# A change to a kernel

A Trainium2 kernel in raw Bass. Each change is traced through the code before it is run; then its result is given, and at the end why.

## The inputs

The reference program's inputs, by name, type and shape:

~~~text
dense_ctx: float32 [512, 16]
ids: int32 [512, 8]
tbl_0: float32 [1250, 1024]
tbl_1: float32 [1250, 1024]
tbl_2: float32 [1250, 1024]
tbl_3: float32 [1250, 1024]
tbl_4: float32 [1000, 1024]
tbl_5: float32 [12500, 1024]
tbl_6: float32 [1250, 1024]
tbl_7: float32 [1000, 1024]
W_top1: float32 [1040, 512]
b_top1: float32 [512]
W_top2: float32 [512, 256]
b_top2: float32 [256]
W_top3: float32 [256, 1]
L0_rec_Wn1: float32 [1024, 1024]
L0_rec_bn1: float32 [1024]
L0_rec_Wn2: float32 [1024, 1024]
L0_rec_bn2: float32 [1024]
L0_rec_Wa1: float32 [2048, 1024]
L0_rec_ba1: float32 [1024]
L0_rec_Wa2: float32 [1024, 1024]
L0_rec_ba2: float32 [1024]
L0_rec_Wo1: float32 [2048, 1024]
L0_rec_bo1: float32 [1024]
L0_rec_Wo2: float32 [1024, 1024]
L0_rec_bo2: float32 [1024]
L0_rec_not_idx: int32 [2]
L0_rec_and_pairs: int32 [2, 2]
L0_rec_or_pairs: int32 [1, 2]
~~~

## The kernel

This version passes the check below. Parts that the changes do not touch are left out, as marked.

~~~python
from contextlib import ExitStack
import concourse.bass as bass
from concourse import mybir
FP32 = mybir.dt.float32
FP32R = mybir.dt.float32r
INT32 = mybir.dt.int32
ALU = mybir.AluOpType
ACT = mybir.ActivationFunctionType
AX = mybir.AxisListType
P = 128
B = 512
F = 8
H = 1024
KT = H // P
Q = 4
QC = H // Q
GROUPS = B // 32
BT = B // P
D1, D2, DENSE = 512, 256, 16
DG = 32
TOP1_PIECES = D1 // P
SLOTS = 8
PAIR_SLOTS = SLOTS - 2
SLOT_BUF = [0, 1, 4, 5, 6, 7, 6, 7]
T0_BUF, T1_BUF = 0, 1
ROW_BUF, SETUP_BUF = 2, 7
V_BUF, Z_BUF, TOP_BUF, LAST_BUF = 4, 5, 6, 7
BN1, BN2, BA1, BO1, BA2, BO2, BT1, BT2, W3 = 0, 8, 16, 24, 32, 40, 48, 52, 54
COLS = 56
C_ROW4, C_ROW, C_FIELD, C_BUF = 0, 8, 16, 24
CONSTS = 32
I_TILE, I_PICK, I_GROUP = 0, BT * F, BT * F + SLOTS
INTS = I_GROUP + GROUPS * F
P1, P2, Q5, Q6, Q7, P4, Q3 = range(7)
ORDER = [(P1, P2, Q5, Q6, Q7, P4, Q3), (P1, P2, Q5, Q3, Q6, Q7, P4), (P1, P2, Q5, Q6, Q7, P4, Q3)]
BANK_A, BANK_B = 4, 0
IDLE_PRODUCTS = 18
def bank_of(m):
    return (m + 4) % 8
STAGE_ENTRY = [0, 7, 14]
STAGE_HALVES = [1, 1, 2]
OZ, Z, TOP = 28, 32, 40
ENTRIES = 42
QUARTERS_OF = [4] * OZ + [8] * (Z - OZ) + [4] * (ENTRIES - Z)
Z_PARTS = [(6, 0, 0), (6, 1, 0), (7, 0, 0), (7, 1, 0), (7, 1, 1), (7, 0, 1), (6, 1, 1), (6, 0, 1)]
KEPT_X = (Z + 4, Z + 5)
def x_slot(e):
    return 4 * (e % 2) if e < Z + 4 else 4 * ((e + 1) % 2)
FIRST = [sum(QUARTERS_OF[:e]) for e in range(ENTRIES + 1)]
QUARTERS = FIRST[ENTRIES]
PIECES = QUARTERS // 2 + 1
DENSE_K = 8 * KT + TOP1_PIECES
def half_batch(i):
    return slice(256 * i, 256 * i + 256)
def stage_of(e):
    return 0 if e < 7 else 1 if e < 14 else 2
def product_of(e):
    s = stage_of(e)
    return ORDER[s][(e - STAGE_ENTRY[s]) // STAGE_HALVES[s]]
def half_of(e):
    s = stage_of(e)
    return (e - STAGE_ENTRY[s]) % STAGE_HALVES[s]
def last_half(e):
    return half_of(e) == STAGE_HALVES[stage_of(e)] - 1
def entry_of(s, j, half=0):
    return STAGE_ENTRY[s] + ORDER[s].index(j) * STAGE_HALVES[s] + half
def matrix_of(e):
    return stage_of(e) + half_of(e)
LOADED = {P1: (0, 0), P2: (1, 0), Q7: (0, 1), Q3: (1, 1)}
ADDED = {Q5: (0, 1), Q6: (1, 1), Q7: (1, 1), P4: (1, 0)}
R_SLOT = 4
R_PIECES = [2 * e + h for s in range(3) for j in ORDER[s] if j in (P2, Q7, Q3) for half in range(STAGE_HALVES[s])
            for e in [entry_of(s, j, half)] for h in range(2)]
def raw_slot(n):
    if n >= 2 * OZ:
        return (n - 2 * OZ) % 7
    if n in R_PIECES:
        return R_SLOT + R_PIECES.index(n) % 3
    s, half = stage_of(n // 2), half_of(n // 2)
    if s == 0 and product_of(n // 2) in (Q6, P4):
        return 2 + n % 2
    return 2 * (half if s == 2 else s) + n % 2
RAW_LOADED, W_SUMMED = {}, {}
# ... lines 84 to 92 left out
def x_done(e, kk):
    return x0_done(1, 2 * e + kk) if e < 2 else 8 + 2 * (e - 2 - sum(e >= i for i in KEPT_X)) + kk + 1
def x0_done(h, pair):
    return 4 * h + pair + 1
KEPT = [{P1: "C11", P2: "C22", Q6: "C12", Q7: "C22"}, {P1: "C11", Q5: "C22", Q6: "C12"},
        {P1: "C11", Q6: "C12", Q7: "C22"}]
COMBINED = [{P2: ("C11", 9, 10), Q7: ("C22", 2, 3), Q3: ("C12", 1, 1)},
# ... lines 100 to 102 left out
def kept_count(s, j, m):
    return 4 * (sum(len(KEPT[i]) for i in range(s)) + list(KEPT[s]).index(j)) + m + 1
def ev_count(s, which, m):
    return 12 * s + 4 * [c for c, _, _ in COMBINED[s].values()].index(which) + m + 1
def combined_in(t, step):
    found = []
    for e in range(OZ):
        if last_half(e):
            s, j = stage_of(e), product_of(e)
            for m in range(4):
                if j in COMBINED[s] and FIRST[e] + m + COMBINED[s][j][1 + step] == t:
                    found.append((s, j, m))
    return found
SUMS_AT = {
    (0, S1, 0): (4, 5), (0, S2, 0): (7, 8), (0, S3, 0): (11, 12), (0, S4, 0): (14, 15),
    (1, S1, 0): (28, 29), (1, S3, 0): (30, 31), (1, S2, 0): (32, 33), (1, S4, 0): (34, 36),
    (2, S1, 0): (65, 67), (2, S1, 1): (68, 71), (2, S3, 0): (72, 74), (2, S2, 0): (75, 76),
    (2, S3, 1): (76, 77), (2, S2, 1): (79, 80), (2, S4, 0): (81, 82), (2, S4, 1): (83, 84),
}
SUMS = sorted((t, key, i) for key, at in SUMS_AT.items() for i, t in enumerate(at))
SUM_COUNT = {(*key, i): n + 1 for n, (t, key, i) in enumerate(SUMS)}
SPLIT_AT = {1: (2, 3), 2: (2, 3), 13: (2, 3), TOP: (0, 1)}
TURNS_AT = {1: (3, 4), 2: (13, 15, 17, 19), 3: (22, 23, 25, 27), 4: (35, 37, 39, 41),
            5: (55, 56, 59, 60), 6: (95, 99, 103, 107), 7: (111, 112, 117, 119)}
def sum_done(s, which, half, kk):
    return max(SUM_COUNT[s, which, half, i] for i in range(2)) if s == 0 else SUM_COUNT[s, which, half, kk]
def dlrm_tower(nc, table, ints, weights, cols, consts, identity, dense_t, w_dense, out, zero_row):
    table_quarters = table.rearrange("v (q c) -> (v q) c", q=Q)
    with ExitStack() as ctx:
        def sb(name, shape, dt):
            return ctx.enter_context(nc.sbuf_tensor(name, shape, dt))
        def sem(name):
            return ctx.enter_context(nc.semaphore(name))
        XR = sb("XR", [P, 8, KT, B], FP32)
        XO = sb("XO", [P, 8, 2, B], FP32R)
        WO = sb("WO", [P, 2, 2, 1024], FP32R)
        WR = sb("WR", [P, 7, 1024], FP32)
        ident = sb("ident", [P, P], FP32R)
        col = sb("col", [P, COLS], FP32)
        rows0 = sb("rows0", [P, 2, BT], INT32)
        rows = sb("rows", [P, SLOTS - 1, GROUPS], INT32)
        rows_rest = sb("rows_rest", [P, BT, F], INT32)
        tab = sb("tab", [P, 8], INT32)
        inv = sb("inv", [P, 1], FP32)
        wti = sb("wti", [P, 2], FP32)
        final_bias = sb("final_bias", [P, KT], FP32)
        PS = ctx.enter_context(nc.psum_tensor("PS", [P, KT, B], FP32))
        XO_f = XO[:, :, :, :].rearrange("p k s b -> p k s b")
        WO_t = WO[:, :, :, :].rearrange("p r s (m k c) -> p r s m k c", m=2, k=4)
        def flat(buf):
            return XR[:, buf, :, :].rearrange("p k b -> p (k b)")
        setup_f = flat(SETUP_BUF)
        at = [0]
        def scratch(n):
            at[0] += n
            return setup_f[:, at[0] - n:at[0]]
        int_in = scratch(INTS).bitcast(INT32)
        cst = scratch(CONSTS)
        ident_in = scratch(P)
        row4 = scratch(GROUPS * F)
        row_t = scratch(BT * F)
        prod_t = scratch(2 * BT * F)
        rows_f = scratch((SLOTS - 1) * GROUPS)
        rows0_f = scratch(2 * BT)
        hot = scratch(SLOTS * F)
        in_pair, rest, is_not, wx, tmp8 = (scratch(F) for _ in range(5))
        both = scratch(2 * PAIR_SLOTS * F)
# ... lines 170 to 175 left out
        cnt = scratch(1)
        prods = scratch((SLOTS - 1) * GROUPS * F)
        def rest_tile(b):
            k = 2 * (b % 2)
            return XR[:, V_BUF + b // 2, k:k + 2, :].rearrange("p k b -> p (k b)")
        Lf = flat(LAST_BUF)
        dense_raw = Lf[0:3 * DG, 0:B + D1]
        dense_x, dense_w = XO[0:3 * DG, KT - 1, 0, :], XO[0:3 * DG, KT - 1, 1, :]
        h2 = [Lf[:, 2 * B + B * k:3 * B + B * k] for k in range(D2 // P)]
        y_sb = Lf[0:1, 4 * B:5 * B]
        ints_in, consts_in, ident_in_done, cols_in, dense_in, out_done = (
            sem(n) for n in ("ints_in", "consts_in", "ident_in", "cols_in", "dense_in", "out_done"))
        chain = sem("chain")
        rows0_ready, rows1_ready, rows2_ready, ident_ready, setup_done = (
            sem(n) for n in ("rows0_ready", "rows1_ready", "rows2_ready", "ident_ready", "setup_done"))
        x0_in = [sem(f"x0_in{b}") for b in range(BT)]
        x0_turned, x0_raw = sem("x0_turned"), sem("x0_raw")
        x1_in = [sem(f"x1_in{b}") for b in range(2)]
        x1_turned, x1_raw = sem("x1_turned"), sem("x1_raw")
        raw_in = [sem(f"raw_in{r}") for r in range(7)]
        w_sum = [sem(f"w_sum{r}") for r in range(7)]
        w_hi, w_lo = sem("w_hi"), sem("w_lo")
        x_hi, x_lo = sem("x_hi"), sem("x_lo")
        quarter = sem("quarter")
        field_in = {(s, h): sem(f"field_in{s}_{h}") for s in range(2, SLOTS) for h in range(2)}
        field1_in = [sem(f"field1_in{i}") for i in range(2)]
        turned = sem("turned")
        t1_sum, t1_copy, sums = sem("t1_sum"), sem("t1_copy"), sem("sums")
        kept, dve_ev, pair_sums = sem("kept"), sem("dve_ev"), sem("pair_sums")
        c_out = {c: sem(f"{c}_out") for c in ("C11", "C12", "C21", "C22")}
        or_out, zr_ready, z_out = sem("or_out"), sem("zr_ready"), sem("z_out")
        rest_in = [sem(f"rest_in{b}") for b in range(BT)]
        z_part, rest_turned, rest_added = sem("z_part"), sem("rest_turned"), sem("rest_added")
        dense_zero, dense_hi, dense_lo = sem("dense_zero"), sem("dense_hi"), sem("dense_lo")
        top1_out, top_hi, top_lo = sem("top1_out"), sem("top_hi"), sem("top_lo")
        top2_done, h2_ready, y_done, y_ready = (sem(n) for n in ("top2_done", "h2_ready", "y_done", "y_ready"))
        def turned_count(slot, h):
            return 2 if slot == 1 else 4 * (slot - 2) + 2 * h + 4
        def staging(slot, h):
            if (slot, h) == (6, 0):
                return flat(3)[:, 0:8 * QC]
            if slot in (6, 7):
                return flat({(6, 1): 4, (7, 0): 5, (7, 1): 4}[slot, h])[:, 8 * QC:16 * QC]
            if slot == 5:
                return flat(2 + h)[:, 0:8 * QC]
            return flat({1: 4, 2: 5, 3: 6, 4: 7}[slot])[:, 8 * QC * h:8 * QC * (h + 1)]
        def z_place(k):
            return (k + 4) % 8
        def source(e, kk, regs):
            k = 2 * kk
            if e < OZ:
                s, j, half = stage_of(e), product_of(e), half_of(e)
                if s == 2 and j in (P1, P2, P4):
                    slot = (2 if j in (P1, P2) else 4) + half
                    k0 = k + (4 if j == P1 else 0)
                    return XR[:, bass.ds(regs[slot], 1), k0:k0 + 2, :].rearrange("p o k b -> p (o k) b")
                buf, k0 = operand_place(s, j, half)
                return XR[:, buf, k0 + k:k0 + k + 2, :]
# ... lines 234 to 241 left out
        def operand_place(s, j, half):
            if s == 2:
                return {Q5: (2 + half, 4), Q6: (4 + half, 4), Q7: (6 + half, 4), Q3: (4 + half, 0)}[j]
            one, two, s1, s2 = ((0, 1, (2, 4), (3, 0)) if s == 0 else (2, 3, (1, 0), (2, 0)))
            return {P1: (one, 0), P2: (one, 4), Q5: s1, Q6: s2, Q7: (two, 0), P4: (two, 4), Q3: (one, 4)}[j]
        def out_place(s, which):
            one, two = ((2, 3), (0, 1), (2, 3))[s]
            return {"C11": (one, 0), "C12": (one, 4), "C21": (two, 0), "C22": (two, 4)}[which]
        def place(s, which, m):
            buf, k = out_place(s, which)
            return XR[:, buf, k + m, :]
        BIAS = [BN1, BN2, BA1]
        FUNC = [ACT.Relu, ACT.Tanh, ACT.Relu]
        def bias_of(s, which, m):
            c = BIAS[s] + (4 if which in ("C12", "C22") else 0) + m
            return col[:, c:c + 1]
        def x0_bank(pair):
            return PS[:, pair, :].rearrange("p (k b) -> p k b", k=2)
        def pair_regs(eng, slots):
            return {s: eng.value_load(tab[0:1, s - 2:s - 1], min_val=0, max_val=7) for s in slots}
        def k_half(e, kh):
            return 1 - kh if stage_of(e) == 2 else kh
# ... lines 264 to 276 left out
        def quadrant_rows(block, kh):
            return weights[block:block + 2, :, 512 * kh:512 * (kh + 1)].rearrange("m p c -> p m c")
        def raw_piece(slot):
            return WR[:, slot, :].rearrange("p (m c) -> p m c", m=2)
# ... lines 281 to 284 left out
            def load(n):
                slot = raw_slot(n)
                sp.dma_start(raw_piece(slot), quadrant_rows(*block_rows(n))).then_inc(raw_in[slot], 16)
            def load_after(n, split):
                sp.wait_ge(w_lo, split + 1)
                load(n)
# ... lines 291 to 323 left out
        def _(pool):
            pool.wait_ge(rows0_ready, 1)
            for b in range(BT):
                pool.indirect_dma_start(flat(ROW_BUF)[:, H * b:H * (b + 1)], None, table,
# ... lines 328 to 333 left out
            def gather_half(slot, h, groups=range(8)):
                to = staging(slot, h)
                for g in groups:
                    pool.indirect_dma_start(
                        to[:, QC * g:QC * (g + 1)], None, table_quarters,
                        bass.IndirectOffsetOnAxis(ap=rows[:, slot - 1, 8 * h + g:8 * h + g + 1], axis=0),
                    ).then_inc(field_in[slot, h], 16)
            def gather_quarter(i):
                for g in range(4 * i, 4 * i + 4):
                    pool.indirect_dma_start(
                        staging(1, 1)[:, QC * g:QC * (g + 1)], None, table_quarters,
                        bass.IndirectOffsetOnAxis(ap=rows[:, 0, 8 + g:9 + g], axis=0)).then_inc(field1_in[i], 16)
            def add_quadrant(n, split):
                e, h, slot = n // 2, n % 2, raw_slot(n)
                kh, mh = ADDED[product_of(e)]
                kh = k_half(e, kh)
                if n // 2 == entry_of(0, Q6):
                    pool.wait_ge(t1_copy, h + 1)
                elif split is None:
                    pool.wait_ge(raw_in[slot], RAW_LOADED[n])
                else:
                    pool.wait_ge(w_lo, split + 1)
                pool.dma_start(raw_piece(slot), quadrant_rows(8 * matrix_of(e) + 4 * mh + 2 * h, kh),
                               accum_op=ALU.add).then_inc(w_sum[slot], 16)
            def add_piece(s, j, h, half=0):
                e = entry_of(s, j, half)
                before = None if j == Q7 else entry_of(s, {Q5: P1, Q6: Q5, P4: Q6}[j], half)
                add_quadrant(2 * e + h, None if before is None else 2 * before + h)
            pool.wait_ge(rows1_ready, 1)
            for i in range(2):
                gather_quarter(i)
            for h in range(2):
                add_piece(0, Q6, h)
            pool.wait_ge(rows2_ready, 1)
            gather_half(2, 0)
            for h in range(2):
# ... lines 370 to 375 left out
            gather_half(3, 1)
            pool.wait_ge(setup_done, 1)
            gather_half(4, 0)
            for h in range(2):
# ... lines 380 to 420 left out
        def _(act):
# ... lines 422 to 424 left out
            def split_w(n):
                slot = raw_slot(n)
                if n // 2 == entry_of(0, Q5):
                    act.wait_ge(t1_sum, n % 2 + 1)
                elif n in W_SUMMED:
                    act.wait_ge(w_sum[slot], W_SUMMED[n])
                else:
                    act.wait_ge(raw_in[slot], RAW_LOADED[n])
                if n >= 2:
                    act.wait_ge(quarter, 2 * n - 2)
                nc.scalar.activation(WO[:, n % 2, 0, :], WR[:, slot, :], ACT.Copy).then_inc(w_hi, 1)
            def split_x(e, kk):
                if e in KEPT_X:
                    return
                act.wait_ge(quarter, FIRST[e - 1])
                s1 = x_slot(e) + 2 * kk
                scale = 1.0
                if e < OZ:
                    s, j, half = stage_of(e), product_of(e), half_of(e)
                    if j in (Q5, Q6, Q7, Q3):
                        act.wait_ge(sums, sum_done(s, {Q5: S1, Q6: S2, Q7: S3, Q3: S4}[j], half, kk))
                    elif s == 0:
                        act.wait_ge(x1_raw, x0_done(0, 3))
                        act.wait_ge(turned, turned_count(1, 1))
                    elif s == 1:
                        act.wait_ge(c_out[{P1: "C11", P2: "C12", P4: "C22"}[j]], 2 * kk + 2)
                    else:
                        for c in ("C12", "C22") if j == P1 else ("C11", "C21"):
                            act.wait_ge(c_out[c], 8)
                        act.wait_ge(turned, turned_count((4 if j == P4 else 2) + half, 1))
                    if j in (Q6, Q7):
                        scale = -1.0
                elif e < Z:
                    act.wait_ge(turned, turned_count(6 + (e - OZ) // 2, 1))
                elif e < TOP:
                    matrix, kh, _ = Z_PARTS[e - Z]
                    act.wait_ge(pair_sums if matrix == 6 else or_out, 4 * kh + 2 * kk + 2)
                else:
                    act.wait_ge(rest_added if e == TOP else z_out, 2 * kk + 2)
                nc.scalar.activation(XO[:, s1:s1 + 2, 0, :], source(e, kk, regs), ACT.Copy, scale=scale)\
                    .then_inc(x_hi, 1)
            def activate(s, which, m):
                act.wait_ge(dve_ev, ev_count(s, which, m))
                nc.scalar.activation(place(s, which, m), place(s, which, m), FUNC[s],
                                     bias=bias_of(s, which, m)).then_inc(c_out[which], 1)
            def activate_later(t):
                for s, j, m in combined_in(t, 1):
                    activate(s, COMBINED[s][j][0], m)
            def evacuate(t):
                e = max(i for i in range(ENTRIES) if FIRST[i] <= t)
                m = t - FIRST[e]
                if e < OZ:
                    s, j = stage_of(e), product_of(e)
                    if not last_half(e):
                        return
                    if j in KEPT[s]:
                        act.wait_ge(quarter, t + 1)
                        if e == 0:
                            act.wait_ge(x0_turned, x0_done(1, 3))
                        elif s == 2 and j == P1:
                            act.wait_ge(turned, turned_count(5, 0))
                        bank = (BANK_B if j in (P2, Q5) else BANK_A) + m
                        nc.scalar.activation(place(s, KEPT[s][j], m), PS[:, bank, :], ACT.Copy).then_inc(kept, 1)
                    elif j == P4:
                        act.wait_ge(quarter, t + 1)
                        if s == 0:
                            act.wait_ge(sums, sum_done(0, S4, 0, 0))
                        if s == 2:
                            act.wait_ge(turned, turned_count(6, 0))
                        nc.scalar.activation(place(s, "C21", m), PS[:, BANK_A + m, :], FUNC[s],
                                             bias=bias_of(s, "C21", m)).then_inc(c_out["C21"], 1)
                elif e == Z - 1:
                    act.wait_ge(quarter, t + 1)
                    if m == 0:
                        act.wait_ge(pair_sums, KT)
                    nc.scalar.activation(XR[:, 3, m, :], PS[:, bank_of(m), :], ACT.Relu,
                                         bias=col[:, BO1 + m:BO1 + m + 1])\
                        .then_inc(or_out, 1)
                elif e == TOP + 1:
                    act.wait_ge(quarter, t + 1)
                    nc.scalar.activation(XR[:, TOP_BUF, m, :], PS[:, bank_of(m), :], ACT.Relu,
                                         bias=col[:, BT1 + m:BT1 + m + 1])\
                        .then_inc(top1_out, 1)
                    act.wait_ge(top1_out, m + 1)
                    nc.scalar.activation(XO[:, 4 + m, 0, :], XR[:, TOP_BUF, m, :], ACT.Copy).then_inc(top_hi, 1)
            split_w(0)
            split_w(1)
            def x0_hi(h, pair):
                act.wait_ge(x0_turned, x0_done(h, pair))
                nc.scalar.activation(XO[:, 2 * pair:2 * pair + 2, 0, half_batch(h)], x0_bank(pair), ACT.Copy)\
                    .then_inc(x_hi, 1)
            def x0_keep(h, pair):
                act.wait_ge(x_lo, x0_done(h, pair))
                nc.scalar.activation(XR[:, 0, 2 * pair:2 * pair + 2, half_batch(h)], x0_bank(pair), ACT.Copy)\
                    .then_inc(x0_raw, 1)
# ... lines 520 to 535 left out
            act.wait_ge(cols_in, 16)
            regs = {}
            for e in range(ENTRIES):
                n_q = QUARTERS_OF[e]
                split_at = SPLIT_AT.get(e, (1, 2))
                for m in range(n_q):
# ... lines 542 to 552 left out
                    if t == 2:
                        for pair in range(4):
                            act.wait_ge(x1_turned, x0_done(0, pair))
                            nc.scalar.activation(XR[:, 1, 2 * pair:2 * pair + 2, half_batch(0)], x0_bank(pair),
                                                 ACT.Copy).then_inc(x1_raw, 1)
                    if t:
                        evacuate(t - 1)
                    activate_later(t)
                    if t == 4:
                        for h in range(2):
                            act.wait_ge(t1_sum, h + 1)
                            nc.scalar.activation(WR[:, 2 + h, :], WR[:, h, :], ACT.Copy).then_inc(t1_copy, 1)
                    if t == 24:
                        act.wait_ge(setup_done, 1)
                        regs.update(pair_regs(act, range(2, SLOTS)))
            evacuate(QUARTERS - 1)
            for n in range(D2 // P):
                act.wait_ge(top2_done, n + 1)
                nc.scalar.activation(h2[n], PS[:, n, :], ACT.Relu, bias=col[:, BT2 + n:BT2 + n + 1])\
                    .then_inc(h2_ready, 1)
            act.wait_ge(y_done, 1)
            nc.scalar.activation(y_sb, PS[0:1, 2, :], ACT.Copy).then_inc(y_ready, 1)
        @block.vector
        def _(dve):
            links = [0]
            def link(ins):
                links[0] += 1
                ins.then_inc(chain, 1)
                dve.wait_ge(chain, links[0])
            V_ = nc.vector
            gf = "p (g f) -> p g f"
            sf = "p (s f) -> p s f"
            hot_sf = hot.rearrange(sf, f=F)
            row4_gf = row4.rearrange(gf, f=F)
            row_bf = row_t.rearrange(gf, f=F)
            dve.wait_ge(ints_in, 16)
            dve.wait_ge(consts_in, 16)
            V_.tensor_tensor(hot_sf, int_in[:, I_PICK:I_PICK + SLOTS].unsqueeze(2).broadcast_to([P, SLOTS, F]),
                             cst[:, C_FIELD:C_FIELD + F].unsqueeze(1).broadcast_to([P, SLOTS, F]), ALU.is_equal)
            link(V_.tensor_tensor(row_bf, int_in[:, I_TILE:I_TILE + BT * F].rearrange(gf, f=F),
                                  cst[:, C_ROW:C_ROW + F].unsqueeze(1).broadcast_to([P, BT, F]), ALU.add))
            for s in range(2):
                last = V_.tensor_tensor(prod_t[:, BT * F * s:BT * F * (s + 1)].rearrange(gf, f=F), row_bf,
                                        hot_sf[:, s, :].unsqueeze(1).broadcast_to([P, BT, F]), ALU.mult)
            link(last)
            link(V_.tensor_reduce(rows0_f, prod_t.rearrange(gf, f=F), AX.X, ALU.add))
            V_.tensor_copy(rows0[:, :, :].rearrange("p s b -> p (s b)"), rows0_f).then_inc(rows0_ready, 1)
            link(V_.scalar_tensor_tensor(out=row4_gf, in0=int_in[:, I_GROUP:I_GROUP + GROUPS * F].rearrange(gf, f=F),
                                         scalar=float(Q), in1=cst[:, C_ROW4:C_ROW4 + F].unsqueeze(1)
                                         .broadcast_to([P, GROUPS, F]), op0=ALU.mult, op1=ALU.add))
            def slot_rows(first, n):
                for s in range(first, first + n):
                    last = V_.tensor_tensor(prods[:, (s - 1) * GROUPS * F:s * GROUPS * F].rearrange(gf, f=F), row4_gf,
                                            hot_sf[:, s, :].unsqueeze(1).broadcast_to([P, GROUPS, F]), ALU.mult)
                link(last)
                a, b = (first - 1) * GROUPS, (first - 1 + n) * GROUPS
                link(V_.tensor_reduce(rows_f[:, a:b], prods[:, a * F:b * F].rearrange("p (n f) -> p n f", f=F),
                                      AX.X, ALU.add))
                return V_.tensor_copy(rows[:, first - 1:first - 1 + n, :].rearrange("p s g -> p (s g)"), rows_f[:, a:b])
            slot_rows(1, 1).then_inc(rows1_ready, 1)
            dve.wait_ge(ident_in_done, 16)
            V_.tensor_copy(ident[:, :], ident_in).then_inc(ident_ready, 1)
            def split_w(n):
                dve.wait_ge(w_hi, n + 1)
                V_.tensor_tensor(WO[:, n % 2, 1, :], WR[:, raw_slot(n), :], WO[:, n % 2, 0, :].bitcast(FP32),
                                 ALU.subtract).then_inc(w_lo, 1)
            def x0_lo(h, pair):
                dve.wait_ge(x_hi, x0_done(h, pair))
                k = slice(2 * pair, 2 * pair + 2)
                V_.tensor_tensor(XO[:, k, 1, half_batch(h)], x0_bank(pair),
                                 XO[:, k, 0, half_batch(h)].bitcast(FP32), ALU.subtract).then_inc(x_lo, 1)
            split_w(0)
            split_w(1)
            slot_rows(2, 6).then_inc(rows2_ready, 1)
            for h in range(2):
                x0_lo(h, 0)
                x0_lo(h, 1)
                if h:
                    for i in range(2):
                        dve.wait_ge(raw_in[2 + i], 16)
                        V_.tensor_tensor(WR[:, i, :], WR[:, i, :], WR[:, 2 + i, :], ALU.add).then_inc(t1_sum, 1)
                x0_lo(h, 2)
                x0_lo(h, 3)
            def setup_rest():
                V_.tensor_reduce(in_pair, hot[:, 2 * F:].rearrange("p (s f) -> p f s", f=F), AX.X, ALU.max)
                link(V_.tensor_tensor(is_not, hot[:, 0:F], hot[:, F:2 * F], ALU.max))
                V_.tensor_scalar(wx, is_not, -1.0, 1.0, ALU.mult, ALU.add)
                link(V_.tensor_scalar(rest, in_pair, -1.0, 1.0, ALU.mult, ALU.add))
                V_.tensor_reduce(cnt, rest, AX.X, ALU.add)
                link(V_.tensor_tensor(wx, wx, rest, ALU.mult))
                V_.scalar_tensor_tensor(out=prod_t[:, 0:BT * F].rearrange(gf, f=F), in0=row_bf, scalar=-float(zero_row),
                                        in1=wx.unsqueeze(1).broadcast_to([P, BT, F]), op0=ALU.add, op1=ALU.mult)
                link(V_.tensor_scalar(cnt, cnt, 1.0, float(PAIR_SLOTS // 2), ALU.mult, ALU.add))
                V_.tensor_scalar(rows_rest[:, :, :], prod_t[:, 0:BT * F].rearrange(gf, f=F), 1.0, float(zero_row), ALU.mult, ALU.add)
                V_.reciprocal(inv[:, :], cnt)
                for j in range(2):
                    V_.tensor_tensor(both[:, j * PAIR_SLOTS * F:(j + 1) * PAIR_SLOTS * F].rearrange(sf, f=F),
                                     hot_sf[:, 2:, :], hot_sf[:, j, :].unsqueeze(1).broadcast_to([P, PAIR_SLOTS, F]),
                                     ALU.mult)
                    V_.tensor_tensor(wt_prod[:, j * F:(j + 1) * F], hot_sf[:, j, :], rest, ALU.mult)
                V_.tensor_copy(buf_f, cst[:, C_BUF:C_BUF + PAIR_SLOTS])
                link(V_.tensor_tensor(tmp8, hot_sf[:, 0, :], hot_sf[:, 1, :], ALU.mult))
                V_.tensor_reduce(sel, both.rearrange("p (n f) -> p n f", f=F), AX.X, ALU.add)
                V_.tensor_reduce(wt, wt_prod.rearrange("p (n f) -> p n f", f=F), AX.X, ALU.add)
                link(V_.tensor_reduce(same, tmp8, AX.X, ALU.add))
                for j, t_buf in enumerate((T0_BUF, T1_BUF)):
                    link(V_.tensor_scalar(buf_d, buf_f, -1.0, float(t_buf), ALU.mult, ALU.add))
                    link(V_.tensor_tensor(buf_d, buf_d, sel[:, j * PAIR_SLOTS:(j + 1) * PAIR_SLOTS], ALU.mult))
                    if j == 0:
                        V_.tensor_scalar(same, same, -1.0, 1.0, ALU.mult, ALU.add)
                    else:
                        V_.tensor_tensor(wt[:, 0:1], wt[:, 0:1], same, ALU.mult)
                    link(V_.tensor_tensor(buf_f, buf_f, buf_d, ALU.add))
                V_.tensor_copy(tab[:, 0:PAIR_SLOTS], buf_f)
                V_.tensor_scalar(wti[:, :], wt, inv[:, 0:1], None, ALU.mult)
                dve.wait_ge(cols_in, 16)
                link(V_.scalar_tensor_tensor(out=final_bias[:, :], in0=col[:, BA2:BA2 + KT], scalar=2.0,
                                             in1=col[:, BO2:BO2 + KT], op0=ALU.mult, op1=ALU.add))
                V_.tensor_scalar(final_bias[:, :], final_bias[:, :], inv[:, 0:1], None, ALU.mult).then_inc(setup_done, 1)
            def split_x(e, kk):
                if e in KEPT_X:
                    return
                s1 = x_slot(e) + 2 * kk
                dve.wait_ge(x_hi, x_done(e, kk))
                hi, lo = XO[:, s1:s1 + 2, 0, :].bitcast(FP32), XO[:, s1:s1 + 2, 1, :]
                if e < OZ and product_of(e) in (Q6, Q7):
                    V_.scalar_tensor_tensor(out=lo, in0=source(e, kk, regs), scalar=-1.0, in1=hi, op0=ALU.mult,
                                            op1=ALU.subtract).then_inc(x_lo, 1)
                else:
                    V_.tensor_tensor(lo, source(e, kk, regs), hi, ALU.subtract).then_inc(x_lo, 1)
            def turn(slot, i):
                if slot == 1:
# ... lines 685 to 695 left out
                V_.transpose(XR[:, SLOT_BUF[slot], :, b:b + 128].rearrange("p k (g b) -> p g k b", b=32),
                             staging(slot, h)[:, 1024 * (i % 2):1024 * (i % 2 + 1)]
                             .rearrange("p (g h k) -> p g k h", g=4, k=KT)).then_inc(turned, 1)
            def of_slot(slot, k):
                return XR[:, bass.ds(regs[slot], 1), k:k + 2, :].rearrange("p o k b -> p (o k) b")
            def operand_sum(s, which, half, i):
                def made(w, part):
                    dve.wait_ge(sums, SUM_COUNT[s, w, half, part])
                if s == 0:
                    sl = slice(256 * i, 256 * i + 256)
                    a11, a12, a21, a22 = (XR[:, b, k:k + 4, sl] for b in (0, 1) for k in (0, 4))
                    s1, s3, s2, s4 = XR[:, 2, 4:8, sl], a21, XR[:, 3, 0:4, sl], a12
                    if which == S1:
                        if i == 0:
                            dve.wait_ge(x1_raw, x0_done(0, 3))
                        else:
                            dve.wait_ge(turned, turned_count(1, 1))
                    elif which == S3:
                        dve.wait_ge(x0_raw, x0_done(i, 1))
                    elif which == S4:
                        dve.wait_ge(x0_raw, x0_done(i, 3))
                else:
                    k = 2 * i
                    lo, hi = slice(k, k + 2), slice(4 + k, 6 + k)
                    if s == 1:
                        a11, a12, a21, a22 = XR[:, 2, lo, :], XR[:, 2, hi, :], XR[:, 3, lo, :], XR[:, 3, hi, :]
                        s1, s3, s2, s4 = XR[:, 1, lo, :], a21, a11, a12
                        for c in {S1: ("C21", "C22"), S3: ("C11",), S4: ("C12",)}.get(which, ()):
                            dve.wait_ge(c_out[c], 2 * i + 2)
                    else:
                        a11, a12, a21, a22 = (of_slot(slot + half, k0) for slot in (2, 4) for k0 in (4 + k, k))
                        s1, s3 = XR[:, 2 + half, hi, :], XR[:, 6 + half, hi, :]
                        s2, s4 = XR[:, 4 + half, hi, :], XR[:, 4 + half, lo, :]
                        if which == S1:
                            for c in ("C11", "C12", "C21", "C22"):
                                dve.wait_ge(c_out[c], 8)
                            dve.wait_ge(turned, turned_count(4 + half, 1))
                if which == S3:
                    made(S1, i)
                    out, one, two = s3, a21, a11
                elif which == S2:
                    made(S1 if s == 0 else S3, i)
                    out, one, two = s2, a11, s1
                elif which == S4:
                    made(S2, i)
                    out, one, two = s4, a12, s2
                else:
                    out, one, two = s1, a21, a22
                V_.tensor_tensor(out, one, two, ALU.subtract).then_inc(sums, 1)
# ... lines 745 to 765 left out
            def evacuate(t):
                e = max(i for i in range(ENTRIES) if FIRST[i] <= t)
                m = t - FIRST[e]
                if e < OZ:
                    return
                if e in (Z + 3, TOP - 1):
                    dve.wait_ge(quarter, t + 1)
                    k = m
                    if e == TOP - 1:
                        k = 4 + m
                        dve.wait_ge(rest_added, k + 1)
                    V_.scalar_tensor_tensor(out=XR[:, Z_BUF, z_place(k), :], in0=PS[:, bank_of(k), :], scalar=inv[:, 0:1],
                                            in1=XR[:, 0, k, :], op0=ALU.mult, op1=ALU.add)\
                        .then_inc(z_part if e == Z + 3 else z_out, 1)
                elif e == TOP + 1:
                    dve.wait_ge(top_hi, m + 1)
                    V_.tensor_tensor(XO[:, 4 + m, 1, :], XR[:, TOP_BUF, m, :], XO[:, 4 + m, 0, :].bitcast(FP32),
                                     ALU.subtract).then_inc(top_lo, 1)
            def add_rest(k):
                dve.wait_ge(rest_turned, k + 1)
                to = XR[:, Z_BUF, z_place(k), :] if k < 4 else XR[:, 0, k, :]
                if k < 4:
                    dve.wait_ge(z_part, k + 1)
                V_.scalar_tensor_tensor(out=to, in0=PS[:, bank_of(k % 4), :], scalar=inv[:, 0:1], in1=to,
                                        op0=ALU.mult, op1=ALU.add).then_inc(rest_added, 1)
            def pair_sum(t):
                e = max(i for i in range(ENTRIES) if FIRST[i] <= t)
                m = t - FIRST[e]
                if e >= OZ or stage_of(e) != 2 or not last_half(e) or product_of(e) not in (P4, Q3):
                    return
                c, other = ("C11", "C21") if product_of(e) == P4 else ("C12", "C22")
                for which in (c, other):
                    dve.wait_ge(c_out[which], 8 + m + 1)
                V_.tensor_tensor(place(2, c, m), place(2, c, m), place(2, other, m), ALU.add).then_inc(pair_sums, 1)
            regs = {}
            for e in range(ENTRIES):
                split_at = SPLIT_AT.get(e, (1, 2))
                for m in range(QUARTERS_OF[e]):
# ... lines 804 to 808 left out
                            V_.tensor_tensor(to[lo, :], dense_raw[lo, B * i:B * (i + 1)], to[lo, :].bitcast(FP32),
                                             ALU.subtract).then_inc(dense_lo, 1)
                    if t:
                        evacuate(t - 1)
                    combine(t)
                    if t and t % 2 == 0:
                        split_w(t // 2 + 1)
                    for kk in range(2):
                        if m == split_at[kk] and 2 <= e + 1 < ENTRIES:
                            split_x(e + 1, kk)
                    if t >= 2:
                        pair_sum(t - 2)
                    if t == 12:
                        setup_rest()
                    for slot, at in TURNS_AT.items():
                        for i in range(len(at)):
                            if at[i] == t:
                                turn(slot, i)
                    for at, key, i in SUMS:
                        if at == t:
                            operand_sum(*key, i)
                    if t == 24:
                        dve.wait_ge(setup_done, 1)
                        regs.update(pair_regs(dve, range(2, SLOTS)))
                    if e in (TOP - 2, TOP - 1):
                        add_rest(4 * (e - TOP + 2) + m)
                    if FIRST[Z] <= t < FIRST[Z] + 8:
                        k = t - FIRST[Z]
                        if k == 0:
                            dve.wait_ge(x_lo, x_done(Z - 1, 1))
                            V_.memset(dense_raw, 0.0).then_inc(dense_zero, 1)
                        V_.tensor_scalar(XR[:, 0, k, :], XR[:, 0, k, :], wti[:, 0:1], final_bias[:, k:k + 1],
                                         ALU.mult, ALU.add).then_inc(zr_ready, 1)
                        dve.wait_ge(zr_ready, 2 * k + 1)
                        V_.scalar_tensor_tensor(out=XR[:, 0, k, :], in0=XR[:, 1, k, :], scalar=wti[:, 1:2],
                                                in1=XR[:, 0, k, :], op0=ALU.mult, op1=ALU.add).then_inc(zr_ready, 1)
            evacuate(QUARTERS - 1)
        @block.tensor
        def _(pe):
            def product(bank, slot, i, x0, first, last, before_k=None, cols=slice(0, B)):
                for k in range(4):
                    if before_k is not None:
                        before_k(k)
                    for n, (ws, xs) in enumerate(((0, 0), (0, 1), (1, 0))):
                        mm = nc.tensor.matmul(PS[:, bank, cols], WO_t[:, slot, ws, i, k, :], XO[:, x0 + k, xs, cols],
                                              start=first and k == 0 and n == 0, stop=last and k == 3 and n == 2,
                                              skip_group_check=True)
                return mm
            def dense_part(m):
                if m == 0:
                    pe.wait_ge(dense_lo, 2)
                return nc.tensor.matmul(PS[:, bank_of(m), :], dense_w[:, P * m:P * (m + 1)], dense_x,
                                        start=False, stop=True, skip_group_check=True)
            def entry(e, first, last, bank_free, and_then=None, mh=0):
                for m in range(QUARTERS_OF[e]):
                    t = FIRST[e] + m
                    if t % 2 == 0:
                        pe.wait_ge(w_lo, t // 2 + 1)
                    if first:
                        bank_free(m)
                    mm = product(bank_of(4 * mh + m), t // 2 % 2, t % 2, x_slot(e), first, last,
                                 (lambda k: k % 2 or pe.wait_ge(x_lo, x_done(e, k // 2))) if m == 0 else None)
                    if and_then is not None:
                        mm = and_then(m)
                    mm.then_inc(quarter, 1)
            pe.wait_ge(ident_ready, 1)
            def turn_rows(rows_, b, k):
                tile = rows_[:, H * b:H * (b + 1)].rearrange("p (c k) -> p k c", k=KT)
                at = 256 * (k % 2) + P * (b % 2)
                return nc.tensor.transpose(PS[:, k // 2, at:at + P], tile[:, k, :], ident[:, :].bitcast(FP32))
            def keep_running(n):
                for _ in range(n):
                    nc.tensor.matmul(PS[:, KT - 1, 0:P], ident[:, :], ident[:, :], start=True, stop=True)
            keep_running(IDLE_PRODUCTS)
            for b in range(2):
                pe.wait_ge(x0_in[b], 16)
                for k in range(4):
                    turn = turn_rows(flat(ROW_BUF), b, k)
                    if b and k % 2:
                        turn.then_inc(x0_turned, 1)
                keep_running(2)
            for k in range(4, KT):
                for b in range(2):
                    turn = turn_rows(flat(ROW_BUF), b, k)
                if k % 2:
                    turn.then_inc(x0_turned, 1)
            keep_running(2)
            def turn_second_half(first):
                for k in range(first, first + 4):
                    if k % 2 == 0:
                        pe.wait_ge(x0_raw, x0_done(0, k // 2))
                    for b in range(2, BT):
                        pe.wait_ge(x0_in[b], 16)
                        turn = turn_rows(flat(ROW_BUF), b, k)
                    if k % 2:
                        turn.then_inc(x0_turned, 1)
            def turn_second_field(first):
                for k in range(first, first + 4):
                    if k % 2 == 0:
                        pe.wait_ge(x0_raw, x0_done(1, k // 2))
                    for b in range(2):
                        pe.wait_ge(x1_in[b], 16)
                        turn = turn_rows(staging(1, 0), b, k)
                    if k % 2:
                        turn.then_inc(x1_turned, 1)
            for e in range(OZ):
                s, j, half = stage_of(e), product_of(e), half_of(e)
                def bank_ready(m, s=s, j=j):
                    if j == P1 and s:
                        pe.wait_ge(c_out["C21"], 4 * (s - 1) + m + 1)
                    elif j == P2 and s == 0:
                        pe.wait_ge(x1_raw, x0_done(0, m))
                    elif j == P2:
                        pe.wait_ge(dve_ev, ev_count(s - 1, "C12", m))
                    elif j == Q5 and P2 in KEPT[s]:
                        pe.wait_ge(kept, kept_count(s, P2, m))
                    elif j == Q5:
                        pe.wait_ge(dve_ev, ev_count(s, "C11", m))
                    elif j == Q6:
                        pe.wait_ge(kept, kept_count(s, P1, m))
                    elif j == Q7:
                        pe.wait_ge(kept, kept_count(s, Q6, m))
                    elif j == P4 and Q7 in KEPT[s]:
# ... lines 932 to 943 left out
                            def x0_there(k, i=i):
                                if k % 2 == 0:
                                    pe.wait_ge(x_lo, x0_done(i, k // 2))
# ... lines 947 to 968 left out
            def or_free(m):
                if m < 4:
                    pe.wait_ge(c_out["C21"], 8 + m + 1)
                else:
                    pe.wait_ge(dve_ev, ev_count(2, "C12", m - 4))
            def no_wait(m):
                pass
# ... lines 976 to 978 left out
            def turn_rest(k):
                for b in range(BT):
                    tile = rest_tile(b).rearrange("p (c k) -> p k c", k=KT)
                    turn = nc.tensor.transpose(PS[:, bank_of(k % 4), P * b:P * (b + 1)], tile[:, k, :],
                                               ident[:, :].bitcast(FP32))
                turn.then_inc(rest_turned, 1)
            for e in range(Z, TOP):
# ... lines 986 to 996 left out
                entry(e, e in (Z, Z + 4), e in (Z + 3, TOP - 1), lambda m, mh=mh: pe.wait_ge(or_out, 4 * mh + m + 1),
                      None, mh)
            entry(TOP, True, False, lambda m: pe.wait_ge(rest_added, 4 + m + 1))
            entry(TOP + 1, False, False, no_wait, dense_part)
            last = PIECES - 1
# ... lines 1002 to 1016 left out
def kernel(**inputs):
# ... lines 1018 to 1023 left out
    zero_row = int(starts[-1])
    def cut(w, m_tiles=KT):
        return w.reshape(P, KT, P, m_tiles).transpose(3, 0, 1, 2).reshape(m_tiles, P, KT * P)
    wa1, wo1 = a["L0_rec_Wa1"], a["L0_rec_Wo1"]
# ... lines 1028 to 1042 left out
    arrays = {
        "table": np.concatenate([*tables, np.zeros((1, H), np.float32)]),
        "ints": np.concatenate([by_tile, np.broadcast_to(picks, (P, SLOTS)), np.tile(by_group, (Q, 1))], axis=1),
# ... lines 1046 to 1054 left out
    for name, x in arrays.items():
        arrays[name] = x = np.ascontiguousarray(x)
        args.append(nc.dram_tensor(name, x.shape, mybir.dt.from_np(x.dtype), kind="ExternalInput").ap())
    out = nc.dram_tensor("out", (B, 1), FP32, kind="ExternalOutput").ap()
# ... lines 1059 to 1062 left out
~~~

## The check

Each version is built for the chip and then run in the instruction-level simulator with its race detector on. The run must end, and the outputs must be finite and agree with the reference within bounds. A version can fail by a data race, a semaphore race, a deadlock, NaN or inf, wrong values, a read of memory that it has not written, or a refusal by the build. The simulator fills memory that was never written with NaN and refuses most reads of bytes that still belong to an earlier tile.

## Change 1, to the kernel above

~~~diff
--- before.py
+++ after.py
@@ -34,7 +34,7 @@
 P1, P2, Q5, Q6, Q7, P4, Q3 = range(7)
 ORDER = [(P1, P2, Q5, Q6, Q7, P4, Q3), (P1, P2, Q5, Q3, Q6, Q7, P4), (P1, P2, Q5, Q6, Q7, P4, Q3)]
 BANK_A, BANK_B = 4, 0
-IDLE_PRODUCTS = 18
+IDLE_PRODUCTS, IDLE_BETWEEN = 44, 8
 def bank_of(m):
     return (m + 4) % 8
 STAGE_ENTRY = [0, 7, 14]
@@ -124,6 +124,7 @@
 SPLIT_AT = {1: (2, 3), 2: (2, 3), 13: (2, 3), TOP: (0, 1)}
 TURNS_AT = {1: (3, 4), 2: (13, 15, 17, 19), 3: (22, 23, 25, 27), 4: (35, 37, 39, 41),
             5: (55, 56, 59, 60), 6: (95, 99, 103, 107), 7: (111, 112, 117, 119)}
+REGS_AT = {38: (2, 3), 40: (4, 5), 42: (6, 7)}
 def sum_done(s, which, half, kk):
     return max(SUM_COUNT[s, which, half, i] for i in range(2)) if s == 0 else SUM_COUNT[s, which, half, kk]
 def dlrm_tower(nc, table, ints, weights, cols, consts, identity, dense_t, w_dense, out, zero_row):
@@ -147,6 +148,7 @@
         wti = sb("wti", [P, 2], FP32)
         final_bias = sb("final_bias", [P, KT], FP32)
         PS = ctx.enter_context(nc.psum_tensor("PS", [P, KT, B], FP32))
+        idle = XO[:, KT - 1, 1, 0:P]
         XO_f = XO[:, :, :, :].rearrange("p k s b -> p k s b")
         WO_t = WO[:, :, :, :].rearrange("p r s (m k c) -> p r s m k c", m=2, k=4)
         def flat(buf):
@@ -186,8 +188,8 @@
         ints_in, consts_in, ident_in_done, cols_in, dense_in, out_done = (
             sem(n) for n in ("ints_in", "consts_in", "ident_in", "cols_in", "dense_in", "out_done"))
         chain = sem("chain")
-        rows0_ready, rows1_ready, rows2_ready, ident_ready, setup_done = (
-            sem(n) for n in ("rows0_ready", "rows1_ready", "rows2_ready", "ident_ready", "setup_done"))
+        idle_ready, rows0_ready, rows1_ready, rows2_ready, ident_ready, setup_done = (
+            sem(n) for n in ("idle_ready", "rows0_ready", "rows1_ready", "rows2_ready", "ident_ready", "setup_done"))
         x0_in = [sem(f"x0_in{b}") for b in range(BT)]
         x0_turned, x0_raw = sem("x0_turned"), sem("x0_raw")
         x1_in = [sem(f"x1_in{b}") for b in range(2)]
@@ -562,9 +564,9 @@
                         for h in range(2):
                             act.wait_ge(t1_sum, h + 1)
                             nc.scalar.activation(WR[:, 2 + h, :], WR[:, h, :], ACT.Copy).then_inc(t1_copy, 1)
-                    if t == 24:
+                    if t in REGS_AT:
                         act.wait_ge(setup_done, 1)
-                        regs.update(pair_regs(act, range(2, SLOTS)))
+                        regs.update(pair_regs(act, REGS_AT[t]))
             evacuate(QUARTERS - 1)
             for n in range(D2 // P):
                 act.wait_ge(top2_done, n + 1)
@@ -585,6 +587,7 @@
             hot_sf = hot.rearrange(sf, f=F)
             row4_gf = row4.rearrange(gf, f=F)
             row_bf = row_t.rearrange(gf, f=F)
+            V_.memset(idle, 0.0).then_inc(idle_ready, 1)
             dve.wait_ge(ints_in, 16)
             dve.wait_ge(consts_in, 16)
             V_.tensor_tensor(hot_sf, int_in[:, I_PICK:I_PICK + SLOTS].unsqueeze(2).broadcast_to([P, SLOTS, F]),
@@ -633,7 +636,7 @@
                         V_.tensor_tensor(WR[:, i, :], WR[:, i, :], WR[:, 2 + i, :], ALU.add).then_inc(t1_sum, 1)
                 x0_lo(h, 2)
                 x0_lo(h, 3)
-            def setup_rest():
+            def rest_setup():
                 V_.tensor_reduce(in_pair, hot[:, 2 * F:].rearrange("p (s f) -> p f s", f=F), AX.X, ALU.max)
                 link(V_.tensor_tensor(is_not, hot[:, 0:F], hot[:, F:2 * F], ALU.max))
                 V_.tensor_scalar(wx, is_not, -1.0, 1.0, ALU.mult, ALU.add)
@@ -645,6 +648,7 @@
                 link(V_.tensor_scalar(cnt, cnt, 1.0, float(PAIR_SLOTS // 2), ALU.mult, ALU.add))
                 V_.tensor_scalar(rows_rest[:, :, :], prod_t[:, 0:BT * F].rearrange(gf, f=F), 1.0, float(zero_row), ALU.mult, ALU.add)
                 V_.reciprocal(inv[:, :], cnt)
+            def pair_setup():
                 for j in range(2):
                     V_.tensor_tensor(both[:, j * PAIR_SLOTS * F:(j + 1) * PAIR_SLOTS * F].rearrange(sf, f=F),
                                      hot_sf[:, 2:, :], hot_sf[:, j, :].unsqueeze(1).broadcast_to([P, PAIR_SLOTS, F]),
@@ -818,8 +822,6 @@
                             split_x(e + 1, kk)
                     if t >= 2:
                         pair_sum(t - 2)
-                    if t == 12:
-                        setup_rest()
                     for slot, at in TURNS_AT.items():
                         for i in range(len(at)):
                             if at[i] == t:
@@ -827,9 +829,13 @@
                     for at, key, i in SUMS:
                         if at == t:
                             operand_sum(*key, i)
-                    if t == 24:
+                    if t == 9:
+                        rest_setup()
+                    elif t == 12:
+                        pair_setup()
+                    if t in REGS_AT:
                         dve.wait_ge(setup_done, 1)
-                        regs.update(pair_regs(dve, range(2, SLOTS)))
+                        regs.update(pair_regs(dve, REGS_AT[t]))
                     if e in (TOP - 2, TOP - 1):
                         add_rest(4 * (e - TOP + 2) + m)
                     if FIRST[Z] <= t < FIRST[Z] + 8:
@@ -871,22 +877,23 @@
                     if and_then is not None:
                         mm = and_then(m)
                     mm.then_inc(quarter, 1)
-            pe.wait_ge(ident_ready, 1)
             def turn_rows(rows_, b, k):
                 tile = rows_[:, H * b:H * (b + 1)].rearrange("p (c k) -> p k c", k=KT)
                 at = 256 * (k % 2) + P * (b % 2)
                 return nc.tensor.transpose(PS[:, k // 2, at:at + P], tile[:, k, :], ident[:, :].bitcast(FP32))
             def keep_running(n):
                 for _ in range(n):
-                    nc.tensor.matmul(PS[:, KT - 1, 0:P], ident[:, :], ident[:, :], start=True, stop=True)
+                    nc.tensor.matmul(PS[:, KT - 1, 0:P], idle, idle, start=True, stop=True)
+            pe.wait_ge(idle_ready, 1)
             keep_running(IDLE_PRODUCTS)
+            pe.wait_ge(ident_ready, 1)
             for b in range(2):
                 pe.wait_ge(x0_in[b], 16)
                 for k in range(4):
                     turn = turn_rows(flat(ROW_BUF), b, k)
                     if b and k % 2:
                         turn.then_inc(x0_turned, 1)
-                keep_running(2)
+                keep_running(IDLE_BETWEEN if b == 0 else 2)
             for k in range(4, KT):
                 for b in range(2):
                     turn = turn_rows(flat(ROW_BUF), b, k)
~~~

### Trace

1. The diff, hunk by hunk.
 - `IDLE_PRODUCTS` goes from 18 to 44, and `IDLE_BETWEEN = 8` is new.
 - `REGS_AT = {38: (2, 3), 40: (4, 5), 42: (6, 7)}` is new.
 - `idle = XO[:, KT - 1, 1, 0:P]` is a view of XO chunk 7, low half, columns 0 to 127.
 - Semaphore `idle_ready` is new.
 - The Scalar engine loads the buffer registers at t = 38, 40, 42 instead of 24.
 - The Vector engine does `V_.memset(idle, 0.0).then_inc(idle_ready, 1)` as its first instruction.
 - `setup_rest` is cut into `rest_setup` (t = 9) and `pair_setup` (t = 12), both now after the turns and sums. Its register loads move to `REGS_AT`.
 - `keep_running` multiplies `idle` by `idle` in place of `ident`. It starts after `idle_ready`, and `ident_ready` is awaited afterwards. The burst after b = 0 becomes 8.

2. Legality of the new operand. `idle` is [128, 128] FP32R in SBUF, and its start is a multiple of 4 bytes. As stationary it has 128 columns and as moving it has N = 128, writing 512 bytes of bank 7 per partition. It has the same shape and dtype as `ident`. Engines other than TensorE may write SBUF, so the memset's target is allowed. No printed rule refuses it.

3. Is `idle` written before its first read? The memset increments `idle_ready` to 1, and PE has `pe.wait_ge(idle_ready, 1)` ahead of the 44 products. The first read is ordered. Products of zero put finite zeros in bank 7.

4. Does `ident` still reach its first reader in time? `pe.wait_ge(ident_ready, 1)` now stands after `keep_running(IDLE_PRODUCTS)` and before the first `turn_rows`. No idle product reads `ident` any more, so every reader follows the wait.

5. Does the idle output collide in PSUM? The target is `PS[:, 7, 0:P]`. The first-half transposes use `PS[:, k // 2, ...]`, banks 0 to 3, and `x0_bank(pair)` also covers 0 to 3. Bank 7 was the target already. Its next user, quarter m = 3 of entry 0 by `bank_of(3) = 7`, is a PE product in program order. That is clear.

6. Who else touches the bytes of `idle`? XO is the live operand buffer. The Vector engine's `x0_lo(h, pair)` writes `XO[:, k, 1, half_batch(h)]` with `k = slice(2 * pair, 2 * pair + 2)`. For (0, 0) it is chunks 0 and 1; for (0, 1) chunks 2 and 3; for (0, 2) chunks 4 and 5; for (0, 3) chunks 6 and 7, plane 1, columns 0 to 255. The last one covers `idle`. The Scalar engine's `x0_hi` writes plane 0 only, so it does not overlap.

7. The memset against `x0_lo(0, 3)`: both are on the Vector engine. Is the write pair ordered? `x0_lo(0, 3)` waits x_hi >= 4, which rests on x0_turned 4, which PE raises after its wait on `idle_ready`. That chain orders them.

8. The idle reads against `x0_lo(0, 3)`. PE's program, with semaphore values:
 - 44 idle products;
 - b = 0: transposes k = 0..3, then 8 idle products;
 - b = 1: transposes k = 0..3, raising x0_turned to 1 (k = 1) and 2 (k = 3), then 2 idle products;
 - k = 4..7 for b = 0, 1, raising x0_turned to 3 (k = 5) and 4 (k = 7);
 - `keep_running(2)`, with no increment attached.
 The Trainium skill's TensorE page states that MATMULs start and complete in program order, and a transpose is a MATMUL. So the increment to 4 covers the 44, the 8 and the first 2 products.

9. Are the last two products covered? They come after the transpose that raises x0_turned to 4. The writer's chain is as follows.
 - Scalar: `act.wait_ge(x0_turned, x0_done(0, 3))`, that is >= 4, then x_hi rises to 4.
 - Vector: `dve.wait_ge(x_hi, x0_done(0, 3))`, that is >= 4, then the subtract writes XO chunks 6 and 7, plane 1.
 Neither link waits on anything PE signals after x0_turned = 4. The final two matmuls read `XO[:, 7, 1, 0:128]` as both stationary and moving operand while this write may already be released.

10. Could a left-out Scalar line supply the missing order? Part of the Scalar sequence (lines 520 to 535) is left out. The counts constrain it: (0, 3) is the fourth x_hi and (1, 0) the fifth, and `x0_hi(1, 0)` is the one that waits for x0_turned 5. The first PE increment after the idle pair is that fifth x0_turned, in `turn_second_half`. `x0_hi(0, 3)` stands before it and asks only for 4. The printed Vector sequence calls `x0_lo(0, 2)` and `x0_lo(0, 3)` back to back with no other wait at h = 0. The printed lines supply no edge.

11. Was this present before the change? The old products read `ident`, which is written once, before `ident_ready`, and never again. The trailing pair then had no writer to meet. The hazard is created by the choice of bytes for `idle`. By duration the write would tend to come later, since a Scalar copy of 512 elements lies between, but that is timing and not an order.

12. Remaining places: setup. At t = 9 `rest_setup` makes `rest`, `cnt`, `rows_rest` and `inv`. At t = 12 `pair_setup` reads `rest` (linked by the chain before `cnt` is reduced), `hot_sf` and `inv`. The `inv` read comes after several links. The chain counter is shared and keeps counting. Scratch lives in buffer 7, and Pool's slot-4 gather, whose staging is buffer 7, waits `setup_done`, still raised at the end of `pair_setup`. The turns that moved ahead of setup, slot 1 at t = 3 and 4, stage from buffer 4. The sum (0, S3, 1) at t = 12 uses buffers 0 and 1.

13. Registers. The first use is `source(14, ...)` or the stage-2 sums. `split_x(14, kk)` runs in entry 13, FIRST[13] = 52, so at t = 54 and 55; the first stage-2 sum is at t = 65. All loads end at t = 42. At t = 38 both engines wait `setup_done` >= 1, raised at t = 12. The Vector waits dropped at 24 protected no read between 24 and 38, as no printed use of `regs`, `inv` or `final_bias` falls there. That part closes.

14. Deadlock: PE waits `idle_ready`, from an instruction that itself waits for nothing, then `ident_ready`, which needs only loads and Vector work not dependent on PE. There is no cycle.

15. Weighing. Setup split, register loads and bank 7 hold. The unordered pair is the last `keep_running(2)` reading XO chunk 7, plane 1, columns 0 to 127, against `x0_lo(0, 3)` writing them. The missing order does not depend on the schedule, so a detector that goes by semaphore order should report it early in the run. The idle result itself is unused, so wrong values are not expected from it. The forecast is a data race in SBUF; the remaining doubt is a wait hidden in the left-out Scalar lines or a detector that sees only accesses overlapping in time.

Verdict before the run: it fails with a data race (chance of passing: 12 in 100).

### Result

The version was refused by the build.

~~~text
AssertionError: memset: ap has dtype dt.float32r, which MEMSET cannot write (the compiler back end fails NEFF generation with NCC_IXCG864, an ISA check); memset a float32 bitcast of the access pattern instead, ap.bitcast(dt.float32), which fills it with the constant's float32 bits (a float32r matmul truncates the low 12 mantissa bits of whatever the tile holds)
  line 1066, in kernel: dlrm_tower(nc, *args, out, zero_row)
  line 577, in dlrm_tower: @block.vector
  line 590, in _: V_.memset(idle, 0.0).then_inc(idle_ready, 1)
~~~

## Trying a fix

The build refuses `V_.memset(idle, 0.0)`, line 590 of the failing version: MEMSET cannot write dt.float32r. `XO` is declared FP32R, so the added view `idle = XO[:, KT - 1, 1, 0:P]` has that dtype. For the memset, step 2 checked only engine and space. The write must go through a float32 bitcast, which fills the same bytes with zeros, while the matmuls keep FP32R.

The refusal hid the race of step 9: the closing `keep_running(2)` reads `idle` after x0_turned reaches 4, which can release `x0_lo(0, 3)`. Only the products before `pe.wait_ge(ident_ready, 1)` need `idle`, so `ident` becomes the default operand and the opening burst passes `idle`. This also covers the bursts in the loop over b. No other printed memset has an FP32R target.

~~~diff
--- before.py
+++ after.py
@@ -588,5 +588,5 @@
             row4_gf = row4.rearrange(gf, f=F)
             row_bf = row_t.rearrange(gf, f=F)
-            V_.memset(idle, 0.0).then_inc(idle_ready, 1)
+            V_.memset(idle.bitcast(FP32), 0.0).then_inc(idle_ready, 1)
             dve.wait_ge(ints_in, 16)
             dve.wait_ge(consts_in, 16)
@@ -882,9 +882,9 @@
                 at = 256 * (k % 2) + P * (b % 2)
                 return nc.tensor.transpose(PS[:, k // 2, at:at + P], tile[:, k, :], ident[:, :].bitcast(FP32))
-            def keep_running(n):
+            def keep_running(n, by=ident[:, :]):
                 for _ in range(n):
-                    nc.tensor.matmul(PS[:, KT - 1, 0:P], idle, idle, start=True, stop=True)
+                    nc.tensor.matmul(PS[:, KT - 1, 0:P], by, by, start=True, stop=True)
             pe.wait_ge(idle_ready, 1)
-            keep_running(IDLE_PRODUCTS)
+            keep_running(IDLE_PRODUCTS, idle)
             pe.wait_ge(ident_ready, 1)
             for b in range(2):
~~~

The memset now writes float32 zeros. All 44 readers of `idle` precede the transposes that raise x0_turned, so the subtract into those bytes follows them through x0_turned and x_hi. The remaining bursts read `ident` after `ident_ready`, as before the change. No semaphore count or space total moves. The remaining risk is the moved setup and register loads, where a left-out line may use a register before t = 38; that seems unlikely. Chance of passing: 85 in 100.

The patched version passed the check.

The pass confirms that the bitcast cures the refusal. It does not prove the race: the unpatched order was never run past the build, and no run tested the `ident` hunk alone. It gives up only the use of `idle` in the bursts after `ident_ready`. The patched version was not run on a chip. No other printed place needs mending.

## Why change 1 failed

The deciding rule is that MEMSET takes no float32r destination; it comes from the message. The printed lines before the change never met it: their one memset is `V_.memset(dense_raw, 0.0)`, on a view of the FP32 tensor `XR`, and the idle products read `ident`, which `V_.tensor_copy(ident[:, :], ident_in)` fills.

On a chip. The build refuses this version, so no program exists and nothing reaches a chip.

The trace in hindsight. Step 2 went wrong. It noted that `idle` is FP32R, then checked alignment, the matmul shape and that engines other than TensorE may write SBUF, and closed with "No printed rule refuses it." Whether MEMSET accepts that dtype was assumed. The likeness to `ident` covered the matmul reads alone, because `ident` is written by a copy. The printed code gave a cue: its FP32R tiles are written by activation, copy or arithmetic, and its one memset goes to FP32.

Steps 8 and 9 recount correctly from the printed lines; step 10 also rests on left-out Scalar and TensorE lines, where the calls stand. The race they describe is therefore likely but not shown, and the build stopped before any run could show it. The patched version does not have it: the last `keep_running(2)` reads `ident`, which is not written again in the printed lines. Step 15 ranked a fault of the run first, although a build refusal comes before it.

Step 12 has a slip that decides nothing. The slot 1 turns at t = 3 and 4 did not move ahead of setup, because they already ran before the old `setup_rest` at t = 12. `TURNS_AT` has no turn at t = 9 or 12, so the reordering inside one t moves no turn across setup; part 1 of the sum (0, S3, 0), at t = 12, is the work that moved ahead of the pair part.

To carry over. When a change adds a memset, take the dtype of its destination from the tile's declaration and any bitcast, and check it against what MEMSET may write, separately from what the matmul may read. A float32r tile can be filled there through a float32 bitcast.
